# A change to a kernel

A Trainium2 kernel in raw Bass. Each change is traced through the code before it is run; then its result is given, and at the end why.

## The inputs

The reference program's inputs, by name, type and shape:

~~~text
x: float32 [6250, 256]
src: int32 [200000]
dst: int32 [200000]
edge_type_8: int32 [200000]
edge_weight1: float32 [200000, 1]
L0_gnn_weight: float32 [8, 256, 256]
L0_gnn_bias: float32 [256]
L1_gnn_Wq: float32 [256, 256]
L1_gnn_Wk: float32 [256, 256]
L1_gnn_Wv: float32 [256, 256]
L1_gnn_Wp: float32 [256, 256]
L1_gnn_bp: float32 [256]
L1_gnn_ln1_g: float32 [256]
L1_gnn_ln1_b: float32 [256]
L1_gnn_ln2_g: float32 [256]
L1_gnn_ln2_b: float32 [256]
L1_gnn_W1: float32 [256, 1024]
L1_gnn_b1: float32 [1024]
L1_gnn_W2: float32 [1024, 256]
L1_gnn_b2: float32 [256]
~~~

## The kernel

This version passes the check below. Parts that the changes do not touch are left out, as marked.

~~~python
from contextlib import ExitStack
import numpy as np
import concourse.bass as bass
from concourse import mybir
F32 = mybir.dt.float32
BF16 = mybir.dt.bfloat16
I32 = mybir.dt.int32
I16 = mybir.dt.int16
ALU = mybir.AluOpType
ACT = mybir.ActivationFunctionType
AX = mybir.AxisListType
P = 128
N, D, E = 6250, 256, 200000
REL, HEADS = 8, 8
HD = D // HEADS
# ... lines 16 to 35 left out
QUAD = 4
PAIR_T = T // 2
PAIRS = PAIR_T + W - 1
WALK = 2 * PAIRS
QUADS = WALK // QUAD
WALK_G = WALK // P
assert T % 2 == 0 and WALK % QUAD == 0 and WALK % P == 0
AW = D + HEADS
CH = P // HEADS
CHUNKS = WALK // CH
CHQ = CH // QUAD
ROW_RING = 3 * CHQ
ROW = 2 * D + HEADS
LAG_B = 2 * CHQ
# ... lines 50 to 56 left out
SCALE = 1.0 / float(np.sqrt(HD))
class Count:
    def __init__(self, sem):
        self.sem = sem
    def done(self, e, i):
        e.wait_ge(self.sem, i + 1)
    def free(self, e, i, ring):
        if i >= ring:
            e.wait_ge(self.sem, i - ring + 1)
class Chain:
    def __init__(self, e, sem):
        self.e, self.sem, self.n = e, sem, 0
    def __call__(self, ins):
        self.upto(self.add(ins))
    def add(self, ins):
        ins.then_inc(self.sem, 1)
        self.n += 1
        return self.n
# ... lines 75 to 77 left out
def staggered(chain, items, *steps):
    items = list(items)
    done = [[] for _ in steps]
    for n in range(len(items) + len(steps) - 1):
        for k, step in enumerate(steps):
            if 0 <= n - k < len(items):
                if k:
                    chain.upto(done[k - 1][n - k])
                ins = step(items[n - k])
                done[k].append(chain.add(ins) if ins is not None else 0)
    chain.upto(chain.n)
def build(nc, a, out):
    ctx = ExitStack()
    with ctx:
        def sb(name, cols, dt=F32, rows=P):
            return ctx.enter_context(nc.sbuf_tensor(name, [rows, cols], dt))
        def sem(name):
            return ctx.enter_context(nc.semaphore(name))
# ... lines 96 to 105 left out
        node_a = sb("node_a", (W + 1) * AW)
        EDGE_S = 12928
        big = sb("big", W * D + EDGE_S)
        node_b, edge_s = big[:, 0:W * D], big[:, W * D:]
        walk_s = sb("walk_s", 4 * WALK)
# ... lines 111 to 114 left out
        table = sb("table", (BLOCKS - 1) * BT + CC, I32)
        iota_q = sb("iota_q", 512)
        iota_p, neg_p, one_p = sb("iota_p", 1), sb("neg_p", 1), sb("one_p", 1)
        ident = sb("ident", P)
        early = sb("early", P + 512 + 256 + 480)
        ident_b = sb("ident_b", P, BF16)
        STATS = 3
        stats = sb("stats", STATS * 6)
        mv = sb("mv", W * 2)
        mv2 = sb("mv2", 2 * W * 2)
        rstd, nmr = sb("rstd", W), sb("nmr", W)
        pb = ctx.enter_context(nc.psum_tensor("pb", [P, 8, 512], F32))
        class Cut:
            def __init__(self, region):
                self.region, self.at = region, 0
            def __call__(self, cols, dt=F32):
                words = cols if dt in (F32, I32) else -(-cols // 2)
                piece = self.region[:, self.at:self.at + words]
                self.at += words
                assert self.at <= self.region.shape[1]
                return piece if dt == F32 else piece.bitcast(dt)[:, 0:cols]
        cut = Cut(early)
        tri, ones, iota_s = cut(P), cut(512), cut(512, I16)
        bias0 = cut(D)
        cut = Cut(node_a)
# ... lines 140 to 143 left out
        acc = node_a
        acc_w = node_a[:].rearrange("p (w d) -> p w d", w=W + 1)
        acc_q = node_a[:, AW:]
        cut = Cut(edge_s)
# ... lines 148 to 156 left out
        cut = Cut(node_b)
# ... lines 158 to 174 left out
        SUM_ROWS, SUM_HOTS, SORT_HOTS = 4, 5, 8
        sum_rows = node_b[:, 0:SUM_ROWS * 4 * D].rearrange("p (s k n) -> p s k n", s=SUM_ROWS, k=4)
        cut = Cut(walk_s)
# ... lines 178 to 186 left out
        stay_b = cut(W, BF16)[0:W, :]
        cut = Cut(node_a)
        DIGITS = (P, W)
        sort_rec = cut(T * REC).rearrange("p (j f) -> p j f", f=REC)
        sort_pos, sort_mask, sort_cum, sort_dig = (cut(T) for _ in range(4))
        cut = Cut(walk_s)
        sort_idx = cut(T, I32)
        sort_tot, sort_offs, sort_end = cut(P), cut(P), cut(P)
        unsorted = sb("unsorted", 1, I32)
        cut = Cut(edge_s)
        wqkv = cut(KC * 3 * D).rearrange("p (k n) -> p k n", k=KC)
        x1t = cut(2 * D).rearrange("p (s k n) -> p s k n", s=2, k=KC)
        kv_out = cut(2 * 2 * D).rearrange("p (s n) -> p s n", s=2)
        cut = Cut(node_b)
        recs = cut(WALK_G * P * REC).rearrange("p (g e f) -> p g e f", g=WALK_G, e=P)
        pen_out = cut(WALK_G * PENS, BF16).rearrange("p (g n) -> p g n", g=WALK_G)
        cut = Cut(edge_s)
        UG = -(-PAIR_T // P)
        pair_row, w_row, w_tmp, dst_i = cut(WALK), cut(WALK), cut(WALK), cut(WALK)
        u_row = cut(UG * P)
        pair_col, odd_col, u_col, t_col = cut(WALK_G), cut(WALK_G), cut(UG), cut(WALK_G)
        u_item, odd_i = cut(UG), cut(WALK_G, I32)
        u_int, t_int = cut(UG, I32), cut(WALK_G, I32)
        ends_out = cut(WALK_G * 2).rearrange("p (g f) -> p g f", f=2)
        ends_pad = cut(2)
        ends_in = cut(SPAN * 2).rearrange("p (k f) -> p k f", f=2)
        cont, whole = cut(SPAN), cut(SPAN)
        carry_out = cut(4 * SPAN)
        rows = big[:, 0:ROW_RING * QUAD * ROW].rearrange("p (s k n) -> p s k n", s=ROW_RING, k=QUAD)
        cut = Cut(big[:, ROW_RING * QUAD * ROW:])
# ... lines 217 to 222 stand in the diff
        factor = cut(HEADS)
        off_e = sb("off_e", QUAD * P, BF16)
# ... lines 225 to 231 stand in the diff
        lead_hot, lead_off = sb("lead_hot", LEADS), sb("lead_off", LEADS)
        sel_h, sel_c = sb("sel_h", HEADS), sb("sel_c", 2 * SPAN)[:].rearrange("p (s c) -> p s c", s=2)
        sel_t = sb("sel_t", P, rows=HEADS)
        cut = Cut(edge_s)
        wp = cut(KC * D).rearrange("p (k n) -> p k n", k=KC)
        w1 = cut(KC * FFN).rearrange("p (k n) -> p k n", k=KC)
        w2 = cut(FC * D).rearrange("p (k n) -> p k n", k=FC)
        vec = {n: cut(D) for n in ("bp", "ln1_g", "ln1_b", "ln2_g", "ln2_b", "b2")}
        b1c = cut(FC)
        att_t = cut(2 * D).rearrange("p (s k n) -> p s k n", s=2, k=KC)
        h1_t = cut(2 * KC * 512).rearrange("p (s k n) -> p s k n", s=2, k=KC)
        hid = [r.rearrange("p (k n) -> p k n", k=FC) for r in (cut(FC * 512), walk_s[:, 0:FC * 512])]
        CHUNK = 8
        recip = sb("recip", CHUNK * HEADS)
        roots_s = sb("roots_s", 2 * 3 * CHUNK)
        class Windows:
            def __init__(self, e, name, n):
                self.e, self.n, self.regs = e, n, [e.alloc_register(f"{name}{k}") for k in range(2 * n)]
            def load(self, q):
                r = self.regs[q % 2 * self.n:(q % 2 + 1) * self.n]
                self.e.reg_load(r, table[0:1, q * self.n:(q + 1) * self.n])
                return [self.e.snap(x, min_val=0, max_val=(W - 1) * AW) for x in r]
        s_meet = sem("s_meet")
        meets = {}
        def meet(e):
            k = meets[e] = meets.get(e, 0) + 1
            e.drain().then_inc(s_meet, 1)
            e.wait_ge(s_meet, 5 * k)
        engines = {n: [] for n in ("sync", "gpsimd", "scalar", "tensor", "vector")}
# ... lines 261 to 290 left out
        def turn_x(e, w):
# ... lines 292 to 294 left out
            for k in range(KC):
                ins = e.transpose(pb[:, 5, k * P:(k + 1) * P], x_in[:, x_slot(w), k * P:(k + 1) * P], ident[:])
# ... lines 297 to 319 left out
        def store_xt(e, n):
            w, half = divmod(n, 2)
# ... lines 322 to 324 left out
        def load_whole(e, to, d, landed):
            whole = d.shape[0] // P // P
            e.dma_start(to.rearrange("p (g e) -> p g e", e=P)[:, 0:whole, :],
                        d[0:whole * P * P].rearrange("(g p e) -> p g e", p=P, e=P)).then_inc(landed, 16)
        def load_rest(e, to, d, landed):
            v = to.rearrange("p (g e) -> p g e", e=P)
# ... lines 331 to 356 left out
        def make_consts(e):
# ... lines 358 to 360 left out
            c(e.memset(ident[:], 0.0))
            c(e.affine_select(out=ident[:], in_=ident[:], compare_op=ALU.not_equal, fill=1.0, base=0,
# ... lines 363 to 371 left out
            c(e.tensor_copy(ident_b[:], ident[:]))
# ... lines 373 to 380 left out
        def edges_float(e):
# ... lines 382 to 403 left out
            for src, sh, ms, to, one in ((c_c, None, P - 1, loc_c, 1),
                                         (pos_c, 8, None, hi_c, 0), (pos_c, None, 255, lo_c, 0)):
                c(e.tensor_copy(int_c, src))
                if sh is not None:
# ... lines 408 to 410 left out
                c(e.tensor_scalar(to, int_c, float(one), None, ALU.add))
        PACK_BANKS = (0, 1, 6, 7)
        def edges_turn(e):
# ... lines 414 to 421 left out
            for n, (v, g0) in enumerate(packs):
                if n >= 4:
                    e.wait_ge(s_cols, n - 3)
                for g in range(g0, min(g0 + 4, RAW_G)):
                    ins = e.transpose(pb[:, PACK_BANKS[n % 4], (g - g0) * P:(g - g0 + 1) * P],
                                      turned[v][1].rearrange("p (g e) -> p g e", e=P)[:, g, :], ident[:])
# ... lines 428 to 437 left out
        def edges_cols(e):
# ... lines 439 to 446 left out
            e.dma_start(bias0, a["L0_gnn_bias"].rearrange("(a d) -> a d", a=1).to_broadcast([P, D]))\
# ... lines 448 to 452 left out
            for n, (v, g0) in enumerate(packs):
                e.wait_ge(s_turned, n + 1)
                cols = min(T - g0 * P, 512)
                to = turned[v][2]
                e.activation(to[:, g0 * P:g0 * P + cols], pb[:, PACK_BANKS[n % 4], 0:cols], ACT.Copy)\
# ... lines 458 to 474 left out
        def order_io(e):
            for n, (src, _) in enumerate(passes):
# ... lines 477 to 480 left out
        def order_rank(e):
            c = Chain(e, s_sv)
            for n, digits in enumerate(DIGITS):
# ... lines 484 to 497 left out
                c(e.tensor_tensor(sort_offs[:, 0:digits], sort_end[:, 0:digits], pb[:, 1, 0:digits], ALU.subtract))
# ... lines 499 to 501 left out
                for d in range(digits):
                    c(e.tensor_scalar(sort_mask, sort_dig, float(d), None, ALU.is_equal))
                    c(e.tensor_tensor_scan(sort_cum, ones[:, 0:1].to_broadcast([P, T]), sort_mask,
# ... lines 505 to 508 left out
        def order_count(e):
            for n, digits in enumerate(DIGITS):
# ... lines 511 to 514 left out
        def order_move(e):
            for n, (_, to) in enumerate(passes):
                e.wait_ge(s_ranked, n + 1)
                for j in range(T):
                    e.indirect_dma_start(to.rearrange("t (e f) -> (t e) f", f=REC),
                                         bass.IndirectOffsetOnAxis(ap=sort_idx[:, j:j + 1], axis=0),
# ... lines 521 to 528 left out
        built, weighed, moved, kept, perms, placed, got, carried, parted = (Count(sem("s_" + n)) for n in (
            "built", "weighed", "moved", "kept", "perms", "placed", "got", "carried", "parted"))
        hot, summed, added = (Count(sem(n)) for n in ("s_hot", "s_summed", "s_added"))
# ... lines 532 to 540 left out
        def sealing(t, lag):
            b, r = divmod(t - lag, BT)
# ... lines 543 to 557 left out
        def l0_gather(e):
# ... lines 559 to 562 left out
            for i in range(ITEMS):
                q, k = divmod(i, 4)
# ... lines 565 to 567 left out
                e.indirect_dma_start(sum_rows[:, q % SUM_ROWS, k, :], None, xt_table,
                                     bass.IndirectOffsetOnAxis(ap=idx_all[:, i:i + 1], axis=0))\
                    .then_inc(s_rows[q % SUM_ROWS], 16)
        def l0_scalar(e):
            def weigh(t):
                built.done(e, t)
                moved.free(e, t, SORT_HOTS)
                for v, byte in enumerate((lo_c, hi_c, loc_c)):
                    ins = e.activation(hot_v[:, t % SORT_HOTS, v, :], hot_q[:, t % SORT_HOTS, :], ACT.Copy,
                                       scale=byte[:, t:t + 1])
# ... lines 578 to 587 left out
            def slot(t):
# ... lines 589 to 591 left out
                if b is not None:
                    keep(b)
                b = sealing(t, 20)
                if b is not None and b < BLOCKS - 1:
# ... lines 596 to 610 left out
        def l0_tensor(e):
# ... lines 612 to 620 left out
            def turn_pos(b):
                n = tiles_of(b)
                e.wait_ge(s_pos, b + 1)
                e.transpose(ps_pos[:, 0:n], pos_r[0:n, b % 2, :], ident[0:n, 0:n]).then_inc(s_post, 1)
            def sort(t):
                b, u = divmod(t, BT)
# ... lines 627 to 631 left out
                vals = hot_v[:, t % SORT_HOTS, :, :].rearrange("p v q -> p (v q)")
                e.matmul(pb[:, 0, 0:3 * P], hot_c[:, t % SORT_HOTS, 0:P], vals, start=(u == 0), stop=last,
                         skip_group_check=True)
                ins = e.matmul(pb[0:COLS - P, 1, 0:3 * P], hot_c[:, t % SORT_HOTS, P:COLS], vals, start=(u == 0),
                               stop=last, skip_group_check=True)
                ins.then_inc(moved.sem, 1)
            def place(b):
# ... lines 639 to 645 left out
                for to, terms in ((ps_idx, ((lo, 0), (hi, 1))), (ps_loc, ((loc, 0),))):
                    for n, (v, m) in enumerate(terms):
                        e.matmul(to, kept_b[:, 0, v], perm_b[:, m, 0, :], start=(n == 0), stop=False,
                                 skip_group_check=True)
                        e.matmul(to, kept_b[0:R, 1, v], perm_b[0:R, m, 1, :], start=False, stop=False,
                                 skip_group_check=True)
                        ins = e.matmul(to, before[:, v], part_perm[:, m, :], start=False, stop=(n == len(terms) - 1),
                                       skip_group_check=True)
# ... lines 654 to 660 left out
            def slot(t):
# ... lines 662 to 664 left out
                if b is not None:
                    place(b)
                b = sealing(t, 18)
                if b is not None and b < BLOCKS - 1:
# ... lines 669 to 694 left out
            def total(i):
                q, k = divmod(i, 4)
# ... lines 697 to 699 left out
                added.free(e, i, SUM_BANKS)
# ... lines 701 to 707 left out
        def l0_vector(e):
            win = Windows(e, "l0_win", QUAD)
            here = e.alloc_register("l0_base")
            c = Chain(e, s_rank)
            at = {}
# ... lines 713 to 728 left out
            def offsets(b):
# ... lines 730 to 737 left out
                c(e.tensor_tensor(new_w, pages, pages0, ALU.subtract))
                c(e.tensor_tensor_scan(end, ones[:, 0:W], new_w, 0.0, ALU.add, ALU.add))
                c.add(e.scalar_tensor_tensor(part_w, pages0, -float(P), then, ALU.mult, ALU.add))
                c(e.tensor_tensor(start_w, end, new_w, ALU.subtract))
# ... lines 742 to 749 left out
                c.add(e.tensor_tensor(diag_w[0:W, 0, :], ident[0:W, 0:W], new_w[0:W, :], ALU.mult))
                c(e.tensor_tensor(diag_w[0:W, 1, :], ident[0:W, 0:W], start_w[0:W, :], ALU.mult))
# ... lines 752 to 756 left out
                c.add(e.tensor_tensor(dest[:, b, :], dest[:, b, :], col_win, ALU.subtract))
# ... lines 758 to 785 left out
            def finish(b):
# ... lines 787 to 795 left out
                c.add(e.tensor_scalar(table[0:1, bass.ds(base_of(b), CC)], ps_wrow, float(W - 1), float(AW),
# ... lines 797 to 814 left out
            def hots(t):
                k = t % SORT_HOTS
                moved.free(e, t, SORT_HOTS)
# ... lines 818 to 820 left out
            def permute(b):
# ... lines 822 to 831 left out
                e.tensor_scalar(stay_b, ident[0:W, 0:W], stay[0:W, b:b + 1], None, ALU.mult).then_inc(perms.sem, 1)
            def collect(b):
                placed.done(e, b)
                at_b = base_of(b)
                e.tensor_copy(idx_all[:, bass.ds(at_b, CC)], ps_idx)
                e.tensor_copy(loc_all[:, bass.ds(at_b, CC)], ps_loc).then_inc(got.sem, 1)
            def slot(t):
# ... lines 839 to 841 left out
                if b is not None:
                    permute(b)
                b = sealing(t, 14)
                if b is not None:
                    collect(b)
                rank_part(t)
            def add(i):
                if i % QUAD == 0:
                    for k, w in enumerate(win.load(i // QUAD)):
                        at[i + k] = w
                summed.done(e, i)
                added.free(e, i, 1)
                to = acc[:, bass.ds(at[i], D)]
                e.tensor_tensor(to, to, pb[:, SUM_AT + i % SUM_BANKS, 0:D], ALU.add).then_inc(added.sem, 1)
# ... lines 856 to 873 left out
            for i in range(ITEMS):
                got.done(e, block_of(i))
                summed.free(e, i, SUM_HOTS)
# ... lines 877 to 895 left out
        def mid_io(e):
            e.wait_ge(s_xpad, 1)
            for k, ws in enumerate(chunks):
# ... lines 899 to 904 left out
            for n, name in enumerate(("L1_gnn_Wq", "L1_gnn_Wk", "L1_gnn_Wv")):
# ... lines 906 to 915 left out
        def mid_vector(e):
            c = Chain(e, s_n1)
            e.memset(x1[:, W - 1, :], 0.0).then_inc(s_xpad, 1)
            c(e.memset(acc_w[:, :, D:AW], 0.0))
# ... lines 920 to 942 left out
        def mid_tensor(e):
            def turn(w):
# ... lines 945 to 947 left out
                for k in range(KC):
                    ins = e.transpose(pb[:, w % 2, k * P:(k + 1) * P], x1[:, w, k * P:(k + 1) * P], ident[:])
                ins.then_inc(s_nt, 1)
            e.wait_ge(s_wq, 48)
            turn(0)
            for w in range(W):
                if w + 1 < W:
                    turn(w + 1)
# ... lines 956 to 992 left out
        def walk_io(e):
# ... lines 994 to 996 left out
            e.dma_start(u_col[:, 0:g].unsqueeze(2), last[0:g * P, :].rearrange("(g p) n -> p g n", p=P),
# ... lines 998 to 1014 left out
        def walk_gather(e):
# ... lines 1016 to 1022 left out
            for g in range(WALK_G):
                e.indirect_dma_start(recs[:, g, :, :].rearrange("p e f -> p (e f)"), None, edge_table,
                                     bass.IndirectOffsetOnAxis(ap=t_int[:, g:g + 1], axis=0))\
                    .then_inc(s_recin, 16)
        def walk_vector(e):
# ... lines 1028 to 1051 left out
            c(e.tensor_reduce(sel_h[:], ident[:].rearrange("p (c h) -> p h c", h=HEADS), AX.X, ALU.add))
            c(e.tensor_reduce(sel_c[:, 0, 0:CH], ident[:].rearrange("p (c h) -> p c h", h=HEADS), AX.X, ALU.add))
            c(e.tensor_copy(sel_c[:, 1, 0:CH], sel_c[:, 0, 0:CH][:, ::-1]))
            c(e.tensor_copy(sel_t[:].rearrange("p (c h) -> p c h", h=HEADS),
                            ident[0:HEADS, 0:HEADS].unsqueeze(1).to_broadcast([HEADS, CH, HEADS])))
# ... lines 1057 to 1059 left out
            for b in range(0, WALK, 512):
                n = min(WALK - b, 512)
                c(e.tensor_tensor(w_row[:, b:b + n], pair_row[:, b:b + n], pb[:, b // 512, 0:n], ALU.subtract))
            w_pair = w_row.rearrange("p (i k) -> p i k", k=2)[:, :, 0]
            c(e.tensor_scalar(table[0:1, 0:PAIRS], w_pair[0:1, :], float(AW), None, ALU.mult))
# ... lines 1065 to 1081 left out
            c(e.tensor_scalar(pen_out[:, :, 1:P], flag[:, :, 1:P], 1.0, -LOW, ALU.subtract, ALU.mult))
            for k in range(2):
                c(e.tensor_tensor(flag, node, ends_out[:, :, k:k + 1].to_broadcast([P, WALK_G, P]), ALU.is_equal))
                c(e.tensor_scalar(pen_out[:, :, P + 2 + k * P:P + 2 + (k + 1) * P], flag, 1.0, -LOW,
                                  ALU.subtract, ALU.mult))
# ... lines 1087 to 1097 left out
            c(e.tensor_scalar(base[:, 0, 1:SPAN], con[:, 1:SPAN], 1.0, -LOW, ALU.subtract, ALU.mult))
            c(e.tensor_scalar(base[:, 1, 1:CH], con[:, 1:CH][:, ::-1], 1.0, -LOW, ALU.subtract, ALU.mult))
            c(e.tensor_tensor(step[:, 0, 1:SPAN], con[:, 1:SPAN], who[:, 0:CH], ALU.mult))
            c(e.tensor_tensor(step[:, 1, 1:CH], con[:, 1:CH][:, ::-1], who[:, 1:CH][:, ::-1], ALU.mult))
            c(e.tensor_scalar(step[:, 0, 1:SPAN], step[:, 0, 1:SPAN], 1.0, -LOW, ALU.subtract, ALU.mult))
            c(e.tensor_scalar(step[:, 1, 1:CH], step[:, 1, 1:CH], 1.0, -LOW, ALU.subtract, ALU.mult))
            e.sem_inc(s_carry, 1)
        def walk_tensor(e):
            def spread(col, n):
                for g in range(n):
                    ins = e.matmul(pb[:, g // 4, (g % 4) * P:(g % 4 + 1) * P], col[:, g:g + 1].to_broadcast([P, P]),
                                   ident[:], start=True, stop=True)
                return ins
            e.wait_ge(s_ucol, 1)
            spread(u_col, UG).then_inc(s_urow, 1)
            e.wait_ge(s_tcol, 1)
            spread(t_col, WALK_G).then_inc(s_trow, 1)
            e.wait_ge(s_recin, 16 * WALK_G)
            for g in range(WALK_G):
                if g >= 4:
                    e.wait_ge(s_recc, 3 * (g - 3))
                for f in (DST, SRC, WGT):
                    ins = e.transpose(pb[:, 4 + g % 4, f * P:(f + 1) * P], recs[:, g, :, f], ident[:])
                ins.then_inc(s_rect, 1)
        def walk_scalar(e):
            for g in range(WALK_G):
                e.wait_ge(s_rect, g + 1)
                for f, to in ((DST, dst_i), (SRC, src_i), (WGT, wgt_i)):
                    e.activation(to[:, g * P:(g + 1) * P], pb[:, 4 + g % 4, f * P:(f + 1) * P], ACT.Copy)\
                        .then_inc(s_recc, 1)
        phase(sync=walk_io, gpsimd=walk_gather, vector=walk_vector, tensor=walk_tensor, scalar=walk_scalar)
        s_kv = [sem(f"s_kv{k}") for k in range(ROW_RING)]
        x_spread, x_off, x_hot_t, x_q, x_mul, x_red, x_score = (Count(sem("s_x_" + n)) for n in (
# ... lines 1131 to 1142 stand in the diff
        def chunk_at(n, lag):
            g, r = divmod(n - lag, CHQ)
            return g if r == 0 and 0 <= g < CHUNKS else None
        def at_quad(n):
# ... lines 1147 to 1153 stand in the diff
                e.dma_start(carries[:, g % 2, :], carry_table[g:g + 1, :].to_broadcast([HEADS, 4 * SPAN]))\
                    .then_inc(x_tab[g % 2], 16)
        def tables_in(e, g):
            e.wait_ge(x_tab[g % 2], 16 * (HEADS + 1) * (g // 2 + 1))
        def x_gather(e):
            for q in range(QUADS):
                x_sum.free(e, 2 * q + 1, 2 * ROW_RING)
                for k in range(QUAD):
                    i = q * QUAD + k
                    e.indirect_dma_start(rows[:, q % ROW_RING, k, 0:2 * D], None, kv_table,
                                         bass.IndirectOffsetOnAxis(ap=src_i[:, i:i + 1], axis=0))\
                        .then_inc(s_kv[q % ROW_RING], 16)
        def x_tensor(e):
            win = Windows(e, "x_pwin", 2)
            def spread(q):
                x_off.free(e, q, 1)
                for k in range(QUAD):
                    i = q * QUAD + k
                    ins = e.matmul(pb[:, 4, k * P:(k + 1) * P], dl_b[:, i:i + 1].to_broadcast([P, P]),
                                   ident_b[:], start=True, stop=True)
                ins.then_inc(x_spread.sem, 1)
            def take_q(q):
                at = win.load(q)
                x_hot_t.done(e, q)
                x_mul.free(e, q, 2)
                for k in range(QUAD):
                    ins = e.matmul(pb[:, q % 2 * 2 + k // 2, k % 2 * D:(k % 2 + 1) * D],
                                   hot_t[:, q % 2, k * P:(k + 1) * P], acc_q[:, bass.ds(at[k // 2], D)],
                                   start=True, stop=True)
                ins.then_inc(x_q.sem, 1)
# ... lines 1184 to 1191 stand in the diff
                                       rows[:, q % ROW_RING, i, D:ROW], start=(k == 0), stop=(k == 1))
                    ins.then_inc(x_sum.sem, 1)
            spread(0)
            for n in range(SLOTS):
# ... lines 1196 to 1204 stand in the diff
                    take_q(n)
                g = chunk_at(n, CHQ + 1)
                if g is not None:
                    x_pick.done(e, g)
                    e.matmul(ps_far, ident[0:HEADS, 0:HEADS], carries[:, g % 2, 0:2 * SPAN], start=True, stop=False,
                             skip_group_check=True)
                    e.matmul(ps_far.rearrange("p (s c) -> p s c", s=2)[:, :, 1:SPAN], sel_h[:], picked, start=False,
                             stop=True, skip_group_check=True).then_inc(x_far.sem, 1)
                g = chunk_at(n, CHQ + 2)
                if g is not None:
                    x_chain.done(e, g)
# ... lines 1216 to 1224 stand in the diff
        def x_scalar(e):
            def hot_of(q):
                x_spread.done(e, q)
                x_hot_t.free(e, q, 1)
                e.activation(off_b, pb[:, 4, :], ACT.Abs, bias=neg_p[:]).then_inc(x_off.sem, 1)
                x_off.done(e, q)
                x_q.free(e, q, 2)
                e.activation(hot_t[:, q % 2, :], off_b, ACT.Relu, bias=one_p[:], scale=-1.0).then_inc(x_hot_t.sem, 1)
            def hot_from(q):
                x_hot.free(e, q, 1)
                for k in range(QUAD):
                    i = q * QUAD + k
                    ins = e.activation(off_e[:, k * P:(k + 1) * P], iota_q[:, 0:P], ACT.Abs, bias=dl_f[:, i:i + 1],
                                       scale=-1.0)
                ins.then_inc(x_off_e.sem, 1)
                x_off_e.done(e, q)
                x_sum.free(e, 2 * q + 1, 4)
                e.activation(hot_e[:, q % 2, :], off_e[:], ACT.Relu, bias=one_p[:], scale=-1.0)\
                    .then_inc(x_hot.sem, 1)
            def lead_of(g):
                q = g * CHQ
                x_hot_t.done(e, q)
                x_weight.free(e, g, LEADS)
                e.activation(lead_hot[:, g % LEADS:g % LEADS + 1], hot_t[:, q % 2, 0:1], ACT.Copy)
                e.activation(lead_off[:, g % LEADS:g % LEADS + 1], hot_t[:, q % 2, 0:1], ACT.Identity, bias=one_p[:], scale=-1.0)\
                    .then_inc(x_lead.sem, 1)
            hot_of(0)
            lead_of(0)
            for n in range(SLOTS):
                g = chunk_at(n, LAG_B)
                if g is not None:
                    x_back.done(e, g)
                    at = g * CHQ % ROW_RING
                    x_sum.free(e, 2 * (g * CHQ + CHQ) - 1, 2 * ROW_RING)
                    e.activation(rows[:, at:at + CHQ, :, 2 * D:ROW],
                                 ps_back.rearrange("p (s k h) -> p s k h", s=CHQ, k=QUAD), ACT.Copy)
                    x_scaled.free(e, g, 1)
# ... lines 1262 to 1267 stand in the diff
                if g is not None:
# ... lines 1269 to 1279 stand in the diff
            ats = {}
            def multiply(q):
                x_q.done(e, q)
                e.wait_ge(s_kv[q % ROW_RING], 16 * QUAD * (q // ROW_RING + 1))
                keys = rows[:, q % ROW_RING, :, 0:D].rearrange("p (b k) n -> p b k n", b=2)
                e.tensor_tensor(keys, keys, pb[:, q % 2 * 2:q % 2 * 2 + 2, :].rearrange("p b (k n) -> p b k n", k=2),
                                ALU.mult).then_inc(x_mul.sem, 1)
            def reduce(q):
                x_mul.done(e, q)
                x_score.free(e, q, 2)
                e.tensor_reduce(parts[:, q % 2, :].rearrange("p (k h) -> p k h", h=HEADS),
                                rows[:, q % ROW_RING, :, 0:D].rearrange("p k (h d) -> p k h d", d=HD),
                                AX.X, ALU.add).then_inc(x_red.sem, 1)
            def score_of(q):
                x_red.done(e, q)
                g, s = divmod(q, CHQ)
                x_turn.free(e, g, 2)
                e.scalar_tensor_tensor(score[:, g % 2, s * QUAD * HEADS:(s + 1) * QUAD * HEADS]
                                       .rearrange("p (k h) -> p k h", h=HEADS),
                                       parts[:, q % 2, :].rearrange("p (k h) -> p k h", h=HEADS), SCALE,
# ... lines 1300 to 1316 stand in the diff
                    x_scaled.done(e, q // CHQ)
                to = acc[:, bass.ds(ats[i], AW)]
                e.scalar_tensor_tensor(to, to, same_w[:, i:i + 1], pb[:, 5 + j, 0:AW], ALU.mult, ALU.add)\
                    .then_inc(x_add.sem, 1)
            def within(g):
                tables_in(e, g)
                x_turn.done(e, g)
                c(e.tensor_tensor_scan(fwd[:], pens[:, g % 2, 0:P], ps_turn, LOW, ALU.add, ALU.max))
                c(e.tensor_tensor_scan(top[:, ::-1], pens[:, g % 2, 1:P + 1][:, ::-1], fwd[:, ::-1], LOW,
                                       ALU.add, ALU.max))
                x_far.free(e, g, 1)
                e.tensor_tensor(picked, sel_c[:, :, 0:CH], top[:, 0::P - 1][:, ::-1].unsqueeze(2).to_broadcast([P, 2, CH]),
                                ALU.mult).then_inc(x_pick.sem, 1)
            def chain(g):
                x_far.done(e, g)
                x_given.free(e, g, 2)
                x_chain.free(e, g, 1)
                e.tensor_tensor_scan(chain_out[:, g % 2, :], carries[:, g % 2, 2 * SPAN:], ps_far,
# ... lines 1335 to 1373 stand in the diff
                g = chunk_at(n, CHQ + 2)
                if g is not None:
# ... lines 1376 to 1383 stand in the diff
        f_att, f_turn, f_turned, f_proj, f_z, f_h1, f_w1, f_gelu, f_w2, f_y, f_out = (
            Count(sem("s_f_" + n)) for n in ("att", "turn", "turned", "proj", "z", "h1", "w1", "gelu", "w2", "y",
                                             "out"))
        s_store = sem("s_store")
        groups = [list(range(w, min(w + 4, W))) for w in range(0, W, 4)]
        STEPS = len(chunks) + 4
        def chunk(n):
            return chunks[n] if 0 <= n < len(chunks) else []
        def groups_of(n):
            return [g for g, ws in enumerate(groups) if ws[0] in chunk(n)]
        turns = {}
        for n in range(STEPS):
            for key in [("h1", w) for w in chunk(n - 2)] + [("att", w) for w in chunk(n)]:
                turns[key] = len(turns)
        def f_io(e):
            def load_x1(k):
                lo, hi = chunks[k][0], chunks[k][-1] + 1
                e.dma_start(x1[:, lo:hi, :], x1_store[lo * P:hi * P, :].rearrange("(w p) d -> p w d", p=P))\
                    .then_inc(s_xall[k], 16)
            e.dma_start(wp, a["L1_gnn_Wp"].rearrange("(k p) n -> p k n", p=P)).then_inc(s_fw0, 16)
            for n in vec:
                e.dma_start(vec[n], a["L1_gnn_" + n].rearrange("(a d) -> a d", a=1).to_broadcast([P, D]))\
                    .then_inc(s_fw0, 16)
            load_x1(0)
            e.dma_start(w1, a["L1_gnn_W1"].rearrange("(k p) n -> p k n", p=P)).then_inc(s_fw, 16)
            e.dma_start(b1c, a["L1_gnn_b1"].rearrange("(k p) -> p k", p=P), allow_slow_non_contiguous=True)\
                .then_inc(s_fw, 16)
            e.dma_start(w2, a["L1_gnn_W2"].rearrange("(k p) n -> p k n", p=P)).then_inc(s_fw, 16)
            for k in range(1, len(chunks)):
# ... lines 1413 to 1417 left out
        def f_vector(e):
# ... lines 1419 to 1437 left out
            def roots(n):
                now = [(k, ws) for k, ws in enumerate((chunk(n), chunk(n - 2), chunk(n - 3))) if ws]
# ... lines 1440 to 1461 left out
            def attention(ws):
                n = len(ws)
                den = recip[:, 0:n * HEADS]
                c(e.tensor_scalar(den.rearrange("p (w h) -> p w h", h=HEADS), acc_w[:, ws[0]:ws[-1] + 1, D:AW],
                                  1e-30, None, ALU.max))
                c(e.reciprocal(den, den))
                for i, w in enumerate(ws):
                    v = z(w).rearrange("p (h d) -> p h d", h=HEADS)
                    e.tensor_tensor(v, v, den[:, i * HEADS:(i + 1) * HEADS].unsqueeze(2)
                                    .to_broadcast([P, HEADS, HD]), ALU.mult).then_inc(f_att.sem, 1)
# ... lines 1472 to 1499 left out
        def f_tensor(e):
            e.wait_ge(s_fw0, 16 * (1 + len(vec)))
            def turn(what, w):
                t = turns[what, w]
                f_turned.free(e, t, 2)
                for k in range(KC):
                    ins = e.transpose(pb[:, t % 2, k * P:(k + 1) * P], acc_w[:, w, k * P:(k + 1) * P], ident[:])
                ins.then_inc(f_turn.sem, 1)
            def net_in(g):
                ws = groups[g]
                cols = len(ws) * P
                for w in ws:
                    f_h1.done(e, w)
                    turn("h1", w)
                f_turned.done(e, turns["h1", ws[-1]])
                for f in range(FC):
                    m = g * FC + f
                    f_gelu.free(e, m, 2)
# ... lines 1518 to 1521 left out
            def net_out(g):
                f_gelu.done(e, g * FC + FC - 1)
                for i, w in enumerate(groups[g]):
                    f_y.free(e, w, 2)
# ... lines 1526 to 1529 left out
            def project(ws):
                for i, w in enumerate(ws):
                    for v in ws[i:i + 2] if i == 0 else ws[i + 1:i + 2]:
                        f_att.done(e, v)
                        turn("att", v)
                    f_turned.done(e, turns["att", w])
                    f_z.free(e, w, 2)
# ... lines 1537 to 1551 left out
        def f_scalar(e):
            e.wait_ge(s_fw, 48)
            def net(g):
                ws = groups[g]
                cols = len(ws) * P
                for i, w in enumerate(ws):
                    t = turns["h1", w]
                    f_turn.done(e, t)
                    f_w1.free(e, g * FC + FC - 1, 2 * FC)
# ... lines 1561 to 1563 left out
                for f in range(FC):
# ... lines 1565 to 1567 left out
                    e.activation(hid[g % 2][:, f, 0:cols], pb[:, 4 + (g * FC + f) % 2, 0:cols], ACT.Gelu,
                                 bias=b1c[:, f:f + 1]).then_inc(f_gelu.sem, 1)
            for n in range(STEPS):
                for g in groups_of(n - 2):
                    net(g)
                for w in chunk(n):
                    t = turns["att", w]
                    f_turn.done(e, t)
                    f_proj.free(e, w, 2)
# ... lines 1577 to 1584 left out
        def run(e, name):
            for todo in engines[name]:
                if todo is not None:
# ... lines 1588 to 1621 left out
~~~

## The check

Each version is built for the chip and then run in the instruction-level simulator with its race detector on. The run must end, and the outputs must be finite and agree with the reference within bounds. A version can fail by a data race, a semaphore race, a deadlock, NaN or inf, wrong values, a read of memory that it has not written, or a refusal by the build. The simulator fills memory that was never written with NaN and refuses most reads of bytes that still belong to an earlier tile.

## Change 1, to the kernel above

~~~diff
--- before.py
+++ after.py
@@ -217,6 +217,7 @@
         parts = cut(2 * QUAD * HEADS).rearrange("p (s n) -> p s n", s=2)
         picked, spans = cut(2 * CH).rearrange("p (s c) -> p s c", s=2), cut(2 * CH)
         far = cut(2)
+        neg_id = cut(P)
         cut = Cut(early)
         hot_e = cut(2 * QUAD * P).rearrange("p (s n) -> p s n", s=2)
         off_b = cut(QUAD * P, BF16)
@@ -225,7 +226,7 @@
         hot_t = sb("hot_t", 2 * QUAD * P)[:].rearrange("p (s n) -> p s n", s=2)
         score = sb("score", 2 * P)[:].rearrange("p (s n) -> p s n", s=2)
         fwd, top, peak = (sb(n, P) for n in ("fwd", "top", "peak"))
-        below, expo = sb("below", P + 1), sb("expo", P + 1)
+        expo = sb("expo", P + 1)
         pens = sb("pens", 2 * PENS, BF16)[:].rearrange("p (s n) -> p s n", s=2)
         carries = sb("carries", 2 * 4 * SPAN, rows=HEADS)[:].rearrange("p (s n) -> p s n", s=2)
         chain_out = sb("chain_out", 2 * 2 * SPAN, rows=HEADS)[:].rearrange("p (s n) -> p s n", s=2)
@@ -1131,12 +1132,12 @@
             "spread", "off", "hot_t", "q", "mul", "red", "score"))
         x_off_e = Count(sem("s_x_off_e"))
         x_tab = [sem("s_x_tab0"), sem("s_x_tab1")]
-        x_turn, x_pick, x_far, x_chain, x_given, x_below, x_exp, x_back, x_weight, x_lead, x_scaled = (
-            Count(sem("s_c_" + n)) for n in ("turn", "pick", "far", "chain", "given", "below", "exp", "back",
+        x_turn, x_pick, x_far, x_chain, x_given, x_peak, x_below, x_exp, x_back, x_weight, x_lead, x_scaled = (
+            Count(sem("s_c_" + n)) for n in ("turn", "pick", "far", "chain", "given", "peak", "below", "exp", "back",
                                              "weight", "lead", "scaled"))
         x_hot, x_msg, x_sum, x_add = (Count(sem("s_x_" + n)) for n in ("hot", "msg", "sum", "add"))
         s_ck = sem("s_ck")
-        ps_turn, ps_back = pb[:, 7, 0:P], pb[:, 7, P:2 * P]
+        ps_turn, ps_back = pb[:, 7, 0:P], pb[:, 6, 512 - P:512]
         ps_far, ps_given = pb[0:HEADS, 7, 2 * P:2 * P + 2 * SPAN], pb[:, 7, 2 * P + 40:2 * P + 40 + 2 * SPAN]
         ps_grow = pb[:, 7, 2 * P + 80:2 * P + 80 + HEADS]
         SLOTS = QUADS + LAG_B + 1
@@ -1147,7 +1148,7 @@
             return n if 0 <= n < QUADS else None
         def x_tables(e):
             for g in range(CHUNKS):
-                x_below.free(e, g, 2)
+                x_peak.free(e, g, 2)
                 for h in range(HEADS):
                     e.dma_start(pens[h::HEADS, g % 2, :], pen_table[g * CH:(g + 1) * CH, :]).then_inc(x_tab[g % 2], 16)
                 x_chain.free(e, g, 2)
@@ -1184,8 +1185,12 @@
             def scatter(q):
                 x_hot.done(e, q)
                 x_msg.done(e, q)
+                if q % CHQ == 0:
+                    x_weight.done(e, q // CHQ)
                 for j in range(2):
                     x_add.free(e, 2 * q + j, 2)
+                    if j == 1 and q % CHQ == CHQ - 1 and q < QUADS - 1:
+                        x_weight.done(e, q // CHQ + 1)
                     for k in range(2):
                         i = 2 * j + k
                         ins = e.matmul(pb[:, 5 + j, 0:AW], hot_e[:, q % 2, i * P:(i + 1) * P],
@@ -1196,9 +1201,10 @@
                 g = chunk_at(n, CHQ + 1)
                 if g is not None:
                     x_score.done(e, g * CHQ + CHQ - 1)
-                    x_below.free(e, g, 1)
+                    x_exp.free(e, g, 1)
                     x_weight.free(e, g, 1)
-                    e.transpose(ps_turn, score[:, g % 2, :], ident[:]).then_inc(x_turn.sem, 1)
+                    e.matmul(ps_turn, score[:, g % 2, :], ident[:], start=True, stop=True,
+                             skip_group_check=True).then_inc(x_turn.sem, 1)
                 if at_quad(n + 1) is not None:
                     spread(n + 1)
                 if at_quad(n) is not None:
@@ -1216,9 +1222,15 @@
                     e.matmul(ps_given, sel_t[:], chain_out[:, g % 2, :], start=True, stop=True).then_inc(x_given.sem, 1)
                 g = chunk_at(n, CHQ + 3)
                 if g is not None:
+                    x_peak.done(e, g)
+                    e.matmul(ps_turn, neg_id, peak[:], start=False, stop=True, skip_group_check=True)\
+                        .then_inc(x_below.sem, 1)
                     x_exp.done(e, g)
                     e.matmul(ps_grow, expo[0:HEADS, P:P + 1].to_broadcast([HEADS, P]), ident[0:HEADS, 0:HEADS],
                              start=True, stop=True)
+                    if g:
+                        x_msg.done(e, g * CHQ - 1)
+                        x_add.done(e, 2 * (g * CHQ - 1) - 1)
                     e.transpose(ps_back, expo[:, 0:P], ident[:]).then_inc(x_back.sem, 1)
                 if at_quad(n - LAG_B) is not None:
                     scatter(n - LAG_B)
@@ -1262,6 +1274,8 @@
                     x_lead.done(e, g)
                     e.activation(factor, ps_grow, ACT.Identity, bias=lead_off[:, g % LEADS:g % LEADS + 1],
                                  scale=lead_hot[:, g % LEADS:g % LEADS + 1]).then_inc(x_weight.sem, 1)
+                if at_quad(n + 1 - LAG_B) is not None:
+                    hot_from(n + 1 - LAG_B)
                 if at_quad(n + 1) is not None:
                     hot_of(n + 1)
                 g = chunk_at(n + 1, 0)
@@ -1269,11 +1283,11 @@
                     lead_of(g)
                 g = chunk_at(n, CHQ + 3)
                 if g is not None:
+                    x_peak.done(e, g)
+                    x_back.free(e, g, 1)
+                    e.activation(expo[:, P:P + 1], peak[:, 0:1], ACT.Exp, bias=far[:, 0:1], scale=-1.0)
                     x_below.done(e, g)
-                    x_back.free(e, g, 1)
-                    e.activation(expo[:], below[:], ACT.Exp).then_inc(x_exp.sem, 1)
-                if at_quad(n + 1 - LAG_B) is not None:
-                    hot_from(n + 1 - LAG_B)
+                    e.activation(expo[:, 0:P], ps_turn, ACT.Exp).then_inc(x_exp.sem, 1)
         def x_vector(e):
             win = Windows(e, "x_vwin", 2)
             c = Chain(e, s_ck)
@@ -1300,17 +1314,18 @@
                                        wgt_i[:, q * QUAD:(q + 1) * QUAD].unsqueeze(2).to_broadcast([P, QUAD, HEADS]),
                                        ALU.mult, ALU.add).then_inc(x_score.sem, 1)
             def messages(q):
-                g = q // CHQ
+                g, s = divmod(q, CHQ)
                 x_weight.done(e, g)
                 e.wait_ge(s_kv[q % ROW_RING], 16 * QUAD * (q // ROW_RING + 1))
                 vals = rows[:, q % ROW_RING, :, D:2 * D].rearrange("p k (h d) -> p k h d", h=HEADS)
-                e.tensor_tensor(vals, vals, rows[:, q % ROW_RING, :, 2 * D:ROW].unsqueeze(3)
-                                .to_broadcast([P, QUAD, HEADS, HD]), ALU.mult).then_inc(x_msg.sem, 1)
+                weights = ps_back[:, s * QUAD * HEADS:(s + 1) * QUAD * HEADS].rearrange("p (k h) -> p k h", h=HEADS)
+                e.tensor_tensor(vals, vals, weights.unsqueeze(3).to_broadcast([P, QUAD, HEADS, HD]), ALU.mult)\
+                    .then_inc(x_msg.sem, 1)
+            def targets(q):
+                for k, w in enumerate(win.load(q)):
+                    ats[2 * q + k] = w
             def add(q, j):
                 i = 2 * q + j
-                if j == 0:
-                    for k, w in enumerate(win.load(q)):
-                        ats[2 * q + k] = w
                 x_sum.done(e, i)
                 x_add.free(e, i, 1)
                 if q % CHQ == 0 and j == 0:
@@ -1335,39 +1350,37 @@
                                      chain_out[:, (g + 1) % 2, CH:SPAN], ALU.add, ALU.max).then_inc(x_chain.sem, 1)
             def peaks(g):
                 x_given.done(e, g)
+                x_exp.free(e, g, 1)
                 c(e.tensor_tensor(spans.rearrange("p (s c) -> p s c", s=2), sel_c[:, :, 0:CH],
                                   ps_given.rearrange("p (s c) -> p s c", s=2)[:, :, 0:CH], ALU.mult))
                 c(e.tensor_reduce(far, spans.rearrange("p (s c) -> p s c", s=2), AX.X, ALU.add))
                 c(e.scalar_tensor_tensor(peak[:], pens[:, g % 2, P + 2:2 * P + 2], far[:, 0:1], top[:],
                                          ALU.add, ALU.max))
-                c(e.scalar_tensor_tensor(peak[:], pens[:, g % 2, 2 * P + 2:3 * P + 2], far[:, 1:2], peak[:],
-                                         ALU.add, ALU.max))
-                x_exp.free(e, g, 1)
-                e.tensor_tensor(below[:, P:P + 1], far[:, 0:1], peak[:, 0:1], ALU.subtract)
-                e.tensor_tensor(below[:, 0:P], ps_turn, peak[:], ALU.subtract).then_inc(x_below.sem, 1)
+                e.scalar_tensor_tensor(peak[:], pens[:, g % 2, 2 * P + 2:3 * P + 2], far[:, 1:2], peak[:],
+                                       ALU.add, ALU.max).then_inc(x_peak.sem, 1)
             def rescale(g):
                 x_weight.done(e, g)
                 x_add.free(e, 2 * g * CHQ, 1)
-                at = win.load(g * CHQ)[0]
-                to = acc[:, bass.ds(at, AW)]
+                to = acc[:, bass.ds(ats[2 * g * CHQ], AW)]
                 vals, dens = to[:, 0:D].rearrange("p (h d) -> p h d", h=HEADS), to[:, D:AW]
                 e.tensor_tensor(vals, vals, factor.unsqueeze(2).to_broadcast([P, HEADS, HD]), ALU.mult)
                 e.tensor_tensor(dens, dens, factor, ALU.mult).then_inc(x_scaled.sem, 1)
+            c(e.tensor_scalar(neg_id, ident[:], -1.0, None, ALU.mult))
             for n in range(SLOTS + 1):
                 if at_quad(n - 1) is not None:
                     multiply(n - 1)
+                if at_quad(n - 2) is not None:
+                    score_of(n - 2)
                 g = chunk_at(n, CHQ + 3)
                 if g is not None:
                     peaks(g)
                 g = chunk_at(n, LAG_B + 1)
                 if g is not None:
                     rescale(g)
-                if at_quad(n - LAG_B - 1) is not None:
-                    add(n - LAG_B - 1, 0)
                 if at_quad(n - 1) is not None:
                     reduce(n - 1)
                 if at_quad(n - LAG_B - 1) is not None:
-                    add(n - LAG_B - 1, 1)
+                    add(n - LAG_B - 1, 0)
                 g = chunk_at(n, CHQ + 1)
                 if g is not None:
                     within(g)
@@ -1376,8 +1389,10 @@
                     chain(g)
                 if at_quad(n - LAG_B) is not None:
                     messages(n - LAG_B)
-                if at_quad(n - 1) is not None:
-                    score_of(n - 1)
+                if at_quad(n - LAG_B - 1) is not None:
+                    add(n - LAG_B - 1, 1)
+                if at_quad(n - LAG_B) is not None:
+                    targets(n - LAG_B)
         phase(sync=x_tables, gpsimd=x_gather, scalar=x_scalar, tensor=x_tensor, vector=x_vector)
         s_fw0, s_fw = sem("s_fw0"), sem("s_fw")
         s_fc, s_rooted, s_vars = sem("s_fc"), sem("s_rooted"), sem("s_vars")
~~~

### Trace

1. Hunks in order.
- `neg_id = cut(P)`: 128 fp32 words after `far` in the tail of `big`.
- `below` is dropped.
- New counter `x_peak`; `ps_back` moves from bank 7 to bank 6, columns 384:512.
- `x_tables` frees `pens` on `x_peak`.
- `scatter` gains two waits on `x_weight`.
- `ps_turn` is written by a matmul, freed on `x_exp`.
- New matmul `neg_id`·`peak`, `start=False`, into `ps_turn`; `x_msg` and `x_add` waits precede the `ps_back` transpose.
- ScalarE: `hot_from` moves up; Exp splits in two and reads `peak`, `far`, `ps_turn`.
- `messages` reads `ps_back`; `targets` loads windows.
- `peaks` ends on `x_peak`; `rescale` uses `ats`; the VectorE loop is reordered.

2. Numbers. CH = 16, CHQ = 4, ROW_RING = 12, LAG_B = 8, AW = 264, ROW = 520. For chunk g: turn, `within`, `ps_far` at n = 4g+5; `chain`, `ps_given` at 4g+6; `peaks`, subtraction, Exp, `ps_grow`, `ps_back` at 4g+7; ScalarE copy and `factor` at 4g+8; `rescale` at 4g+9. `scatter(q)` and `messages(q)` at q+8, adds at q+9.

3. Space and `neg_id`. `rows` takes 12·4·520 = 24960 words; the tail needs 64+32+32+2+128 = 258. W is left out, but the memset of `x1[:, W - 1, :]` and N = 6250 suggest W = 49, giving `big` 12544+12928 = 25472 and a tail of 512 words, so 258 fits. `neg_id` is written on VectorE before the loop under `c(...)`; TensorE reads it after `x_peak.done`, which VectorE raises later. What earlier phases kept in those words and whether this phase still reads it rests on the left-out cuts.

4. Written-bits in bank 7. Order of TensorE writes for chunk 0: n=5, `ps_turn` with `start=True` (columns 0:128, 128 partitions, bits set); n=5, `ps_far` with `start=True` on partitions 0:8; n=6, `e.matmul(ps_given, sel_t[:], chain_out[:, g % 2, :], start=True, stop=True)`; n=7, `e.matmul(ps_turn, neg_id, peak[:], start=False, ...)`. `ps_far` and `ps_given` remain in bank 7. Does the last matmul add to the turned scores? The Trainium skill, PSUM — Partial Sum Buffer, states that a first matmul clears the written-bits over the whole 2 KiB bank on every quadrant it writes, and that a matmul without the flag overwrites where the bit is clear. `ps_far` clears quadrant 0. `ps_given` is `pb[:, 7, ...]` with `sel_t` of 128 columns, so it clears all four quadrants and sets bits only at columns 296 onward. At n=7 the bits of columns 0:128 are clear, and `ps_turn` becomes −peak rather than score − peak. `skip_group_check=True` is on both matmuls of the pair, so the group check is switched off. This repeats for every g.

5. Effect of step 4. `expo[:, 0:P]` = exp(−peak), equal, for each head, for all edges of one segment within a chunk, so the weights lose their scores. Is it finite? Both scans take a max with `ps_turn` values, so `top` and `peak` are at least the element's own score; exp(−peak) ≤ exp(−score), moderate for ordinary scores. Padding items are the open case: a very negative `wgt_i` would give a peak near LOW and an overflow to inf, where the old form gave exp(0). Some of the lines that fill `wgt_i` are left out.

6. Bank 7 ordering. The subtraction waits `x_peak.done(g)`, raised by the last instruction of `peaks`; `within` read `ps_turn` under `c(...)` earlier, and `peaks` read `ps_given` under `c(...)`. `chain(g)` read `ps_far` before `x_chain`, which `ps_given` waited for. ScalarE's read of `ps_grow` for g−1 is covered by `x_weight.free(e, g, 1)` at the turn. Exp reads `ps_turn` after `x_below.done`; `ps_grow` follows `x_exp.done(g)`. The turn for g+1 waits `x_exp` ≥ g+1 and `x_weight` ≥ g+1. All closed.

7. Bank 6 ordering, g=1 (n=11). Accessors: scatter j=1 writes, add j=1 reads, `ps_back` transpose, ScalarE copy, `messages`. The transpose waits `x_msg.done(3)` and `x_add.done(5)`: count 6 is add(2,1), the last bank-6 add issued before scatter(3). ScalarE's copy of chunk 0 preceded `x_weight` ≥ 1, already awaited. scatter(3) j=1 then waits `x_weight.done(1)` (≥ 2), so it cannot meet the copy of chunk 1, and add(3,1) follows it through `x_sum`. On VectorE at n=12, `messages(4)` waits `x_weight.done(1)`, after `x_back`. Can scatter(3) j=1 write bank 6 while `messages(4)` reads it? `messages(4)` needs only `x_weight` ≥ 2 and `s_kv`; scatter(3) j=1 needs `x_add` ≥ 6 and `x_weight` ≥ 2. add(3,0) waits `x_sum` ≥ 7, which is j=0 only. add(3,1), which waits for j=1, now comes after `messages(4)`. Nothing orders the two.

8. The same for a middle quad. At n=10 VectorE runs add(1,0) (`x_sum` ≥ 3), `messages(2)`, then add(1,1) (`x_sum` ≥ 4). scatter(1) j=1 writes `pb[:, 6, 0:264]` after `x_add` ≥ 2 only, while `messages(2)` reads `pb[:, 6, 448:480]`. First case: n=9, `messages(1)` against scatter(0) j=1. `rescale(0)` and add(0,0) wait no further than `x_sum` ≥ 1. `multiply(8)` waits `x_q.done(8)`, and `take_q(8)` precedes scatter(0) on TensorE, so it gives no order. `within(1)` waits `x_turn.done(1)`: that turn is issued at TensorE n=9, after scatter(0) at n=8. The Trainium skill, TensorE: Matmul & The Clock Gate, states that matmuls finish in program order, so n=9 is closed. At n=10 `chain(1)` waits `x_far.done(1)`, issued at n=9 before scatter(1): not closed by it. `multiply(9)` waits `take_q(9)`, also before scatter(1). So scatter(1) j=1 and `messages(2)` are unordered: disjoint columns, one bank, all quadrants. The Trainium skill, PSUM — Partial Sum Buffer, counts a TensorE write with a VectorE read at different columns of one bank and quadrant as a collision. For step 7, n=12 holds neither `within` nor `chain`, so that case stands too.

9. Deadlock. At n=11 TensorE needs `x_msg` ≥ 4 and `x_add` ≥ 6; VectorE at n=11 runs `peaks(1)`, add(2,0), `messages(3)`, add(2,1), needing scatter(2) from TensorE n=10. ScalarE at n=11 does `hot_from(4)` (`x_sum` ≥ 6, scatter(2)) before Exp. scatter(3) needs `factor` for g=1 at ScalarE n=12: `x_back` done, `x_scaled` ≥ 1 from VectorE n=9. The turn at n=5 needs `score_of(3)`, now at VectorE n=5 before `within(0)`. The last quad is exempt through `q < QUADS - 1`. No cycle.

10. Registers and SBUF. `targets(q)` at q+8 loads set q%2 after add(q−1,1); its users run at q+9, and the set reloads at q+10. `peaks` waits `x_exp.free` before rewriting `far` and `peak`. `pens` is last read by the instruction that raises `x_peak`. Each VectorE instruction has one PSUM input.

11. Weighing. The overwrite of step 4 is certain but shows only at the final comparison, or as inf if padding scores are extreme. The missing order in bank 6 is structural, arises at n=10 of the first chunk, and is met during the run by a detector that counts bank conflicts; should disjoint columns escape it, wrong values follow. The forecast is a bank conflict between scatter(1) j=1 and `messages(2)`.

Verdict before the run: it fails with a data race (chance of passing: 3 in 100).

### Result

The version failed with a data race.

~~~text
PsumBankConflict: PSUM bank conflict (core 0): DVE READ(pb) and the earlier PE WRITE(pb) both use PSUM bank 6, partitions 0-31, and nothing orders them: the earlier instruction is PE instruction #5942 and engine DVE is only synchronized with PE instructions through #5940.
Prior Instruction I-54251 :  PE Matmult out=[dt.float32@pb_set+3072:[[4096, 128], [1, 264]]] in=[dt.float32@big_set+3896:[[25472, 128], [1, 264]], dt.float32@early_set+896:[[1376, 128], [1, 128]]] start_tensor_calc=False stop_tensor_calc=True tile_size=(128, 128) tile_position=(0, 0)  update:S[s_x_sum]++1
Current Instruction I-105173 : DVE TensorTensor wait:S[s_kv2]>=64 out=[dt.float32@big_set+4416:[[25472, 128], [520, 4], [1, 256]]] in=[dt.float32@big_set+4416:[[25472, 128], [520, 4], [1, 256]], dt.float32@pb_set+3520:[[4096, 128], [1, 32], [0, 32]]] op=AluOpType.mult  update:S[s_x_msg]++1
~~~

## Trying a fix

Step 8 found it: the PE write is `scatter(1)` j=1 (slot 1, i=3, bank 6), the DVE read `messages(2)` (`s_kv2`, column 448). `messages` must wait for the preceding scatter. The two later `start=True` in bank 7, step 4's fault, must go too.

~~~diff
--- before.py
+++ after.py
@@ -1213,5 +1213,5 @@
                 if g is not None:
                     x_pick.done(e, g)
-                    e.matmul(ps_far, ident[0:HEADS, 0:HEADS], carries[:, g % 2, 0:2 * SPAN], start=True, stop=False,
+                    e.matmul(ps_far, ident[0:HEADS, 0:HEADS], carries[:, g % 2, 0:2 * SPAN], start=False, stop=False,
                              skip_group_check=True)
                     e.matmul(ps_far.rearrange("p (s c) -> p s c", s=2)[:, :, 1:SPAN], sel_h[:], picked, start=False,
@@ -1220,5 +1220,6 @@
                 if g is not None:
                     x_chain.done(e, g)
-                    e.matmul(ps_given, sel_t[:], chain_out[:, g % 2, :], start=True, stop=True).then_inc(x_given.sem, 1)
+                    e.matmul(ps_given, sel_t[:], chain_out[:, g % 2, :], start=False, stop=True,
+                             skip_group_check=True).then_inc(x_given.sem, 1)
                 g = chunk_at(n, CHQ + 3)
                 if g is not None:
@@ -1317,4 +1318,5 @@
                 g, s = divmod(q, CHQ)
                 x_weight.done(e, g)
+                x_sum.free(e, 2 * q, 1)
                 e.wait_ge(s_kv[q % ROW_RING], 16 * QUAD * (q // ROW_RING + 1))
                 vals = rows[:, q % ROW_RING, :, D:2 * D].rearrange("p k (h d) -> p k h d", h=HEADS)
~~~

`messages(q)` now waits for `x_sum` ≥ 2q, and `scatter(q)` still waits for `x_msg`, so bank 6 is ordered both ways. `scatter(q-1)` needs no later VectorE work, so no cycle appears. In bank 7 the turn's `start=True` clears all bits; `ps_far` and `ps_given` overwrite clear columns, leaving the turned scores' bits set for the subtraction. Left-out storage users and numerical bounds remain the risk. Chance of passing: 82 in 100.

The patched version passed the check.

The run confirms that the patched version passes the check; it was not run on a chip. The `x_sum` wait cures the bank 6 fault and gives up the overlap of `messages(q)` with `scatter(q-1)` j=1. Putting `add(n - LAG_B - 1, 1)` back before `messages` would also order them. "The two later `start=True`" are of three: `ps_grow` keeps its own, harmless after the subtraction. Of the two matmuls into `ps_far` only the first overwrites clear columns; the second adds to what the first wrote. The bank 7 edits were not tested alone.

## Why change 1 failed

The rule is the one step 8 cites: two engines on one bank and quadrant collide even at disjoint columns, raising an error and mostly returning wrong data to the reader, so a run on a chip goes wrong when the two overlap in time. Before the change `messages` took its weights from `rows` in SBUF, and in this loop only `add` read bank 6, after `x_sum.done(e, i)`.

The trace in hindsight. Step 8 decided it. One phrase there is false: "after `x_add` ≥ 2 only"; `scatter(1)` also waits for `x_hot` ≥ 2 and `x_msg` ≥ 2, neither of which orders it against `messages(2)`.

Step 3 guessed W = 49; the message's row length 25472 agrees with its total for `big`. Step 5 rested on the left-out `wgt_i` lines and stays open; only its first scan reads `ps_turn`, the second takes the max with `fwd`, which leaves the bound on `top` standing. Step 10's "one PSUM input" should read at most one, since `reduce` and `rescale` have none. Step 11's doubt is settled: disjoint columns do not escape the detector. No run showed the overwrite of step 4 or the n = 12 case of step 7; the patched version removes the first and orders the second through the same `x_sum` wait.

To carry over. When a PSUM buffer moves into a bank that another engine also uses, or an access to it is reordered, check that any two accesses by different engines to one bank and quadrant are ordered one way or the other, by a direct wait or through a chain of waits and program order. This holds for reads and writes alike, even where the columns are disjoint.
